# A change to a kernel

A Trainium2 kernel in raw Bass. Each change is traced through the code before it is run; then its result is given, and at the end why.

## The inputs

The reference program's inputs, by name, type and shape:

~~~text
x: float32 [8, 64, 512]
ctx_1024: float32 [8, 512, 512]
L0_xattn_Wg: float32 [512, 512]
L0_xattn_bg: float32 [512]
L0_xattn_Wo: float32 [512, 512]
L0_xattn_bo: float32 [512]
L0_attn_Wq: float32 [512, 512]
L0_attn_Wk: float32 [512, 512]
L0_attn_Wv: float32 [512, 512]
L0_attn_Wb: float32 [4, 512]
L0_attn_conv_q: float32 [512, 4]
L0_attn_conv_k: float32 [512, 4]
L0_attn_conv_v: float32 [512, 4]
L0_attn_fir_s: float32 [4, 128, 3]
L0_attn_fir_m: float32 [4, 128, 15]
L0_attn_fir_l: float32 [4, 128, 63]
L0_attn_gate_w: float32 [4, 5, 512]
L0_attn_gate_b: float32 [4, 5]
L0_attn_log_temp: float32 [4, 1]
L0_attn_eps_param: float32 [4, 1]
L0_attn_norm_w: float32 [128]
L0_attn_Wo: float32 [512, 512]
L0_ffn_gate_w: float32 [8, 512]
L0_ffn_gate_bias: float32 [8]
L0_ffn_w1: float32 [8, 512, 512]
L0_ffn_w3: float32 [8, 512, 512]
L0_ffn_w2: float32 [8, 512, 512]
L0_ffn_sw1: float32 [1024, 512]
L0_ffn_sw3: float32 [1024, 512]
L0_ffn_sw2: float32 [512, 1024]
~~~

## The kernel

This version passes the check below. Parts that the changes do not touch are left out, as marked.

~~~python
from contextlib import ExitStack
import numpy as np
import concourse.bass as bass
from concourse import mybir
P = 128
B, L, D = 8, 64, 512
TK = 512
H, DV = 4, 128
NT = B * L // P
PAIR = P // L
DC = D // P
NTOK = B * L
KS, KM, KL, KC = 3, 15, 63, 4
# ... lines 14 to 26 stand in the diff
R_BO = 0
R_GB = R_BO + D
R_TEMP = R_GB + H * NPROB
R_EPS = R_TEMP + H
R_RB = R_EPS + H
NROW = R_RB + NE
M_ID, M_STRICT, M_INCL, M_L1 = 0, 1, 2, 3
M_BEFORE = M_L1 + 1 + len(LEVELS)
# ... lines 35 to 37 left out
MINB = NTOK * TOPK // P
MAXB = -(-(MINB + NE - 1) // GB) * GB
K_THR = NMASK * P
K_NUM = K_THR + NTOK // P
# ... lines 42 to 44 left out
F32 = mybir.dt.float32
F32R = mybir.dt.float32r
I32 = mybir.dt.int32
# ... lines 48 to 56 stand in the diff
        def sem(name):
            return stack.enter_context(nc.semaphore(name))
        x = sb("x", [P, NT, D])
        xnT = sb("xnT", [P, DC, NTOK])
        early = sb("early", [P, 3, 2048])
        cols = sb("cols", [P, NCOL])
        rows = sb("rows", [P, NROW])
# ... lines 64 to 68 left out
        with ExitStack() as before:
            ring = sb("ring", [P, 4, 8192], held=before)
# ... lines 71 to 83 left out
        bank = [stack.enter_context(nc.psum_tensor(f"bank{i}", [P, 512], F32)) for i in range(8)]
        ident = masks[:, M_ID, :]
        ctxT = [ring[:, t, 0:4096].rearrange("p (b c k) -> p b c k", b=PAIR, c=DC) for t in range(NT)]
        ctx = [ring[:, t, 4096:8192].rearrange("p (b c d) -> p b c d", b=PAIR, c=TK // P) for t in range(NT)]
        wgT, wox, xn = part[:, 0], part[:, 1], part[:, 2]
        yT = early[:, 0, :].rearrange("p (c n) -> p c n", c=DC)
        probs_b = early[:, 1, 0:1024].rearrange("p (i n) -> p i n", i=2)
        probsT_b = early[:, 1, 1024:2048].rearrange("p (i n) -> p i n", i=2)
        oT_b = early[:, 2, 0:1024].rearrange("p (i n) -> p i n", i=2)
# ... lines 93 to 107 stand in the diff
        at = [0]
        def take(n):
            at[0] += n
# ... lines 111 to 117 left out
        mx, mc, nb, c0s, sm, rsm = (take(NT) for _ in range(6))
# ... lines 119 to 142 left out
        rw1, rw2 = (take(NT * NE).rearrange("p (t n) -> p t n", t=NT) for _ in range(2))
        rq = take(NT)
        ld_x = [sem(f"ld_x{t}") for t in range(NT)]
        ld_masks, ld_cols, ld_rows, ld_wg, ld_wox, ld_wqkv, ld_wod = (
            sem(n) for n in ("ld_masks", "ld_cols", "ld_rows", "ld_wg", "ld_wox", "ld_wqkv", "ld_wod"))
        ld_ctxT = [sem(f"ld_ctxT{t}") for t in range(NT)]
        ld_ctx = [sem(f"ld_ctx{t}") for t in range(NT)]
        ld_bg = sem("ld_bg")
        ld_raw = [sem(f"ld_raw{i}") for i in range(3)]
# ... lines 152 to 157 stand in the diff
                 "s_done", "bias_ready", "exp_done", "pT_done", "pT_ready",
                 "oT_done", "oT_ready", "proj_done", "x1_done", "gate_done", "gate_read", "gate_exp_wanted",
                 "gate_exp_done", "qkv_done", "lag0_done", "conv_done", "silu_done", "sq_done", "sumsq_done",
                 "vt_done", "bv_ready", "cc_ready", "ct_done", "ct_ready", "kb_done", "kb_ready", "kk_done",
                 "mt_ready", "at_done", "at_ready", "tt1_ready", "t1_done", "t1_ready", "lt_ready", "yl_done",
                 "yl_ready", "z_done", "zt_done", "t_upd", "tt_upd", "u_done", "u_ready", "o_done", "d_ready",
                 "bc_done", "weighted", "o_ready", "osq_ready", "osum_done", "m_done", "x2_done", "rout_done",
                 "rout_read", "rexp_wanted", "rexp_done", "h1_done", "h3_done", "fsilu_done", "wod_scaled",
                 "xr_hi", "xr_lo", "sel_ready", "pos_done", "expert_ready", "slot_ready",
# ... lines 167 to 174 stand in the diff
        def signal(ins, s):
            for_count[s.name] = for_count.get(s.name, 0) + 1
            ins.then_inc(s, 1)
            return for_count[s.name]
        def after(eng, ins, s):
            eng.wait_ge(s, signal(ins, s))
        def parts(which, r):
            if which == 0 and r % 2 == 1:
                return xe[:, 1].rearrange("p i c n -> p i (c n)")
# ... lines 184 to 192 stand in the diff
            eng.wait_ge(S["expert_ready"], 1)
            return eng.value_load(expert_i[0:1, MAXB + GB - 1:], min_val=MINB - GB, max_val=MAXB - GB)
        block = stack.enter_context(nc.Block())
        @block.sync
        def _(sp):
            sp.dma_start(x[:, 0], x_in[0]).then_inc(ld_x[0], 16)
            sp.dma_start(consts[:], masks_in).then_inc(ld_masks, 16)
            for t in range(1, NT):
                sp.dma_start(x[:, t], x_in[t]).then_inc(ld_x[t], 16)
            sp.dma_start(wgT, wg_in).then_inc(ld_wg, 16)
            sp.dma_start(cols[:], cols_in).then_inc(ld_cols, 16)
            sp.dma_start(rows[:], rows_in).then_inc(ld_rows, 16)
            sp.dma_start(bgrow, bg_in).then_inc(ld_bg, 16)
            for t in range(NT):
                sp.dma_start(ring[:, t, 0:4096], ctxT_in[t]).then_inc(ld_ctxT[t], 16)
                sp.dma_start(ring[:, t, 4096:8192], ctx_in[t]).then_inc(ld_ctx[t], 16)
                if t == 0:
                    sp.dma_start(wox, wox_in).then_inc(ld_wox, 16)
# ... lines 211 to 218 stand in the diff
                if isinstance(expert, int):
                    src = wffn_in[expert, :, 2048 * which:2048 * (which + 1)]
                else:
                    src = wffn_in[bass.ds(expert, 1), :, 2048 * which:2048 * (which + 1)]
                    src = src.rearrange("o p n -> (o p) n")
                sp.dma_start(early[:, which, :], src).then_inc(ld_raw[which], 16)
            for e in range(NSH):
                for which in range(3):
                    load(which, e, NE + e)
                    if e == 1 and which == 0:
                        sp.wait_ge(S["xr_lo"], 2 * NT)
                        sp.dma_start(iota[:], iota_in).then_inc(ld_iota, 16)
            last_group = first_of_last(sp)
# ... lines 232 to 241 left out
            for t in range(NT):
                sp.wait_ge(S["acc_done"], t + 1)
                sp.dma_start(out[t], x[:, t]).then_inc(stored, 16)
            sp.wait_ge(stored, 16 * NT)
        @block.gpsimd
        def _(pool):
# ... lines 248 to 250 left out
            def power(n, lo, width):
                pool.wait_ge(S["pow_wanted"], n)
                pool.tensor_tensor(rs_y[:, lo:lo + width], rs_in[:, lo:lo + width], half[:, 0:width],
                                   ALU.pow).then_inc(S["pow_done"], 1)
            for t in range(2 * NT):
                power(t + 1, t % NT, 1)
            power(2 * NT + 1, 0, 32)
            for l in range(len(LEVELS)):
                for h in range(H):
                    if l == 0:
                        pool.wait_ge(S["mt_ready"], h + 1)
                    else:
                        pool.wait_ge(S["yl_done"], H * (l - 1) + h + 1)
                    m = masks[:, M_L1 + 1 + l, :].unsqueeze(1).broadcast_to([P, NT, P])
                    pool.tensor_tensor(lt[:, h].rearrange("p (t n) -> p t n", t=NT),
                                       mt[:, h].rearrange("p (t n) -> p t n", t=NT), m,
                                       ALU.mult).then_inc(S["lt_ready"], 1)
            for h in range(H):
                pool.wait_ge(S["weighted"], NPROB * (h + 1))
                after(pool, pool.tensor_tensor(branch[0][:, h], branch[0][:, h], branch[1][:, h], ALU.add), pool_step)
                after(pool, pool.tensor_tensor(branch[2][:, h], branch[2][:, h], tm[:, h], ALU.add), pool_step)
                after(pool, pool.tensor_tensor(branch[0][:, h], branch[0][:, h], branch[2][:, h], ALU.add), pool_step)
                pool.tensor_tensor(branch[0][:, h], branch[0][:, h], vP[:, h], ALU.add).then_inc(S["o_ready"], 1)
# ... lines 274 to 289 left out
        def _(pe):
            def transpose_tile(layer, t):
# ... lines 292 to 298 left out
                last.then_inc(S["xT_done"], 1)
# ... lines 300 to 323 left out
            def values(t):
# ... lines 325 to 334 left out
                else:
                    pe.wait_ge(S["o_kept"], t - 1)
# ... lines 337 to 342 left out
            def turn_values(t):
                pe.wait_ge(S["o_kept"], t + 1)
# ... lines 345 to 349 left out
            def project(t):
# ... lines 351 to 359 left out
                last.then_inc(S["proj_done"], 1)
# ... lines 361 to 370 left out
            pe.wait_ge(S["o_kept"], NT)
# ... lines 372 to 389 left out
            for g in range(3 * H):
                j, h = g // H, g % H
                if g >= 3:
                    pe.wait_ge(S["conv_done"], g - 2)
                for c in range(DC):
                    last = pe.matmul(bank[5 + g % 3][:, :], wqkv[:, j, c, h * P:(h + 1) * P], xnT[:, c, :],
                                     start=(c == 0), stop=(c == DC - 1))
                last.then_inc(S["qkv_done"], 1)
# ... lines 398 to 401 left out
            for h in range(H):
                pe.wait_ge(S["silu_done"], h + 1)
                if h >= 2:
                    pe.wait_ge(S["bv_ready"], h - 1)
                for t in range(NT):
                    last = pe.transpose(bank[h % 2][:, t * P:(t + 1) * P], vP[:, h, t * P:(t + 1) * P], ident)
# ... lines 408 to 413 stand in the diff
            last.then_inc(S["ct_done"], 1)
            pe.wait_ge(S["ct_lo"], 1)
            def spread(dst, row):
                pick_row = ident_r[0:24, row:row + 1].broadcast_to([24, P])
                pe.wait_ge(S["identr_ready"], 1)
# ... lines 419 to 428 stand in the diff
                for t in range(NT):
                    s = slice(t * P, (t + 1) * P)
# ... lines 431 to 441 stand in the diff
                    s = slice(t * P, (t + 1) * P)
                    last = pe.transpose(bank[h][:, s], tt[:, h, s], ident)
                last.then_inc(S["t1_done"], 1)
            pe.wait_ge(S["at_ready"], H)
            for l in range(len(LEVELS)):
                final = l == len(LEVELS) - 1
# ... lines 448 to 460 left out
                for h in range(H):
# ... lines 462 to 467 left out
                    for t in range(NT):
                        s = slice(t * P, (t + 1) * P)
                        last = pe.matmul(bank[4 + 2 * (h % 2)][:, s], yy[:, h, s], tt[:, h, s], start=True, stop=True)
                    last.then_inc(S["zt_done"], 1)
                    if not final:
                        for t in range(NT):
                            s = slice(t * P, (t + 1) * P)
# ... lines 475 to 496 stand in the diff
                    s = slice(t * P, (t + 1) * P)
                    last = pe.matmul(bank[4 + h][:, s], yy[:, h, s], att[:, h, s], start=True, stop=True)
                last.then_inc(S["o_done"], 1)
            for n in range(H * NPROB):
# ... lines 501 to 504 left out
                spread(bank[n % 4][:, :], n).then_inc(S["bc_done"], 1)
# ... lines 506 to 519 left out
            pe.wait_ge(S["weighted"], H * NPROB)
# ... lines 521 to 536 left out
            def shared_up(e, f):
# ... lines 538 to 540 left out
                for j, name in ((0, "h1_done"), (1, "h3_done")):
                    w = use_piece(j, e, 0)
                    fs = slice(f * P, (f + 1) * P)
                    products(bank[2 * (n % 2) + j][:, :],
                             [(w[:, wi, c, fs], xe[:, 0, xi, c, :]) for wi, xi in ((0, 0), (0, 1), (1, 0))
                              for c in range(DC)]).then_inc(S[name], 1)
# ... lines 547 to 580 left out
            def gather(J):
                pe.wait_ge(S["pick_ready"], J + NT)
                for u in range(2 * DC):
                    c, i = u // 2, u % 2
                    if u >= 2:
                        pe.wait_ge(S["gx_ready"], 2 * DC // GB * J + u - 1)
# ... lines 587 to 591 left out
                pe.wait_ge(S["gx_ready"], 2 * DC // GB * J + 2 * DC - 1)
                for b in range(GB):
                    products(bank[2][:, 2 * NE * b:2 * NE * (b + 1)],
                             [(pick[:, t, b * P:(b + 1) * P], gate_r[:, t, :])
                              for t in range(NT)]).then_inc(S["gg_done"], 1)
            def routed_up(j, r, which, name):
                w = use_piece(which, NSH + j, r)
                bs = slice((r % GB) * P, (r % GB + 1) * P)
                if which == 0:
                    pe.wait_ge(S["fsilu_done"], NSH * FC + j)
                    if r % GB == 0:
                        pe.wait_ge(S["gg_ready"], j + GB)
# ... lines 604 to 615 left out
            def routed_down(j, r):
# ... lines 617 to 620 left out
                products(bank[3][:, :],
                         [(hTs[:, r % 2, hi, f * P:(f + 1) * P], w[:, wi, f, :]) for f in range(FC)
                          for hi, wi in ((0, 0), (0, 1), (1, 0))]).then_inc(S["ye_done"], 1)
            def give_back(j, r, final=False):
                pe.wait_ge(S["ye_lo"], j + 1)
                pe.wait_ge(S["back_ready"], j + 1)
                for t in range(NT):
                    last = products(bank[4 + t][:, :],
                                    [(back[:, r % 2, t * P:(t + 1) * P], yes[:, r % 2, i, :]) for i in range(2)],
                                    first=False, final=final)
                last.then_inc(S["c_done"], 1)
            def step(j, r):
# ... lines 633 to 644 left out
            with pe.Fori(0, last_group, GB) as done:
                J = done + GB
# ... lines 647 to 658 left out
        def _(act):
            def store_xnT(layer, t):
                act.wait_ge(S["xT_done"], layer * NT + t + 1)
                if layer == 1:
                    act.wait_ge(S["y_done"], NT)
                if layer == 2:
                    act.wait_ge(S["qkv_done"], 3 * H)
                act.activation(xnT[:, :, t * P:(t + 1) * P], bank[t % 2][:, :].rearrange("p (c n) -> p c n", c=DC),
                               ACT.Copy).then_inc(S["xnT_ready"], 1)
# ... lines 668 to 676 left out
            for t in range(NT):
# ... lines 678 to 682 left out
                act.activation(probsT_b[:, t % 2, :], bank[7][:, :], ACT.Copy).then_inc(S["pT_ready"], 1)
# ... lines 684 to 687 left out
                act.activation(o_b[:, t % 2, :], bank[t % 2][:, :], ACT.Copy,
                               scale=rsm[:, t:t + 1]).then_inc(S["o_kept"], 1)
            for t in range(NT):
                store_xnT(1, t)
            def gate_exp(n):
                act.wait_ge(S["gate_exp_wanted"], n)
                if n == 1:
                    after(act, act.activation(itemp, rows[:, R_TEMP:R_TEMP + H], ACT.Exp, scale=-1.0), act_step)
                    act.activation(beta, lg[:, :, 20:24], ACT.Exp, scale=-1.0).then_inc(S["gate_exp_done"], 1)
                else:
                    act.activation(gt, gt, ACT.Exp).then_inc(S["gate_exp_done"], 1)
            def lag0(g):
                act.wait_ge(S["qkv_done"], g + 1)
# ... lines 701 to 704 left out
                act.activation(plane[j][:, h], bank[5 + g % 3][:, :], ACT.Copy,
                               scale=cols[:, w:w + 1]).then_inc(S["lag0_done"], 1)
            def silu(g):
                j, h = g // H, g % H
                act.wait_ge(S["conv_done"], g + 1)
                act.activation(plane[j][:, h], plane[j][:, h], ACT.Silu).then_inc(S["silu_done"], 1)
                if j > 0:
                    i = g - H
                    act.wait_ge(S["silu_done"], g + 1)
# ... lines 714 to 717 left out
            for g in range(1, 3 * H):
                lag0(g)
                silu(g - 1)
# ... lines 721 to 728 stand in the diff
            for l in range(len(LEVELS)):
                for h in range(H):
                    n = H * l + h
                    act.wait_ge(S["yl_done"], n + 1)
# ... lines 733 to 749 stand in the diff
                act.activation(yy[:, h], bank[h][:, :], ACT.Copy).then_inc(S["u_ready"], 1)
            for h in range(H):
                act.wait_ge(S["o_done"], h + 1)
                act.activation(tm[:, h], bank[4 + h][:, :], ACT.Copy).then_inc(S["d_ready"], 1)
            for h in range(H):
# ... lines 755 to 757 left out
                act.activation(sq2[:, h % 2, :], branch[0][:, h], ACT.Square).then_inc(S["osq_ready"], 1)
            def high(which, n, r):
                act.wait_ge(ld_raw[which], 16 * (n + 1))
                act.activation(parts(which, r)[:, 0, :], early[:, which, :], ACT.Copy).then_inc(w_hi[which], 1)
# ... lines 762 to 766 left out
            for t in range(NT):
                act.wait_ge(S["xn_ready"], 2 * NT + t + 1)
                act.activation(xnr[:, 0, t, :], xn[:, t, :], ACT.Copy).then_inc(S["xr_hi"], 1)
                store_xnT(2, t)
                act.wait_ge(S["xnT_ready"], 2 * NT + t + 1)
                act.activation(xe[:, 0, 0, :, t * P:(t + 1) * P], xnT[:, :, t * P:(t + 1) * P],
                               ACT.Copy).then_inc(S["xr_hi"], 1)
# ... lines 774 to 784 left out
            for e in range(NSH):
                for f in range(FC):
# ... lines 787 to 791 left out
                    act.activation(xe[:, 1, 0, f, :], hraw[:, n % 2, :], ACT.Copy).then_inc(S["sh_hi"], 1)
# ... lines 793 to 814 left out
            def keep_gathered(J):
                for u in range(2 * DC):
                    act.wait_ge(S["gx_done"], 2 * DC // GB * J + u + 1)
                    act.activation(xe[:, 0, u % 2, u // 2, :], bank[2 + u % 2][:, :],
                                   ACT.Copy).then_inc(S["gx_ready"], 1)
                act.wait_ge(S["gg_done"], J + GB)
                if not isinstance(J, int):
                    act.wait_ge(S["gw_ready"], J)
                act.activation(gg, bank[2][:, 0:GB * 2 * NE], ACT.Copy).then_inc(S["gg_ready"], GB)
            def turned(j, r):
# ... lines 825 to 827 left out
                act.activation(hTs[:, r % 2, 0, :], bank[2][:, :], ACT.Copy).then_inc(S["hT_hi"], 1)
            def gated_output(j, r):
# ... lines 830 to 833 left out
                act.activation(yes[:, r % 2, 0, :], bank[3][:, :], ACT.Copy,
                               scale=gw[:, r % GB:r % GB + 1]).then_inc(S["ye_hi"], 1)
            def step(j, r, more=True):
# ... lines 837 to 850 left out
            with act.Fori(0, last_group, GB) as done:
                J = done + GB
# ... lines 853 to 862 left out
        def _(dve):
# ... lines 864 to 874 left out
            def begin_norm(t):
                do(dve.bn_stats(stats[:, t, :], x[:, t, :]))
                do(dve.bn_aggr(mv[:, t, :], stats[:, t, :]))
                dve.tensor_scalar(rs_in[:, t:t + 1], mv[:, t, 1:2], 1e-5, None, ALU.add).then_inc(S["pow_wanted"], 1)
            def end_norm(layer, t):
                rsqrt(rq[:, t:t + 1], t, 1)
                if layer >= 1:
                    dve.wait_ge(S["xT_done"], (layer - 1) * NT + t + 1)
                dve.tensor_scalar(xn[:, t, :], x[:, t, :], mv[:, t, 0:1], rq[:, t:t + 1], ALU.subtract,
                                  ALU.mult).then_inc(S["xn_ready"], 1)
# ... lines 885 to 897 left out
            dve.tensor_copy(ident_r[:], ident[:, 0:24]).then_inc(S["identr_ready"], 1)
            for t in range(NT):
                dve.wait_ge(S["y_done"], t + 1)
                dve.tensor_copy(yT[:, :, t * P:(t + 1) * P],
                                bank[2 + t % 2][:, :].rearrange("p (c n) -> p c n", c=DC)).then_inc(S["yT_ready"], 1)
# ... lines 903 to 912 left out
            def add_projection(t):
                dve.wait_ge(S["proj_done"], t + 1)
# ... lines 915 to 922 left out
            for t in range(NT):
# ... lines 924 to 928 left out
                if t >= 2:
                    dve.wait_ge(S["proj_done"], t - 1)
# ... lines 931 to 956 left out
            def gating_3():
                dve.wait_ge(S["gate_exp_done"], 2)
                do(dve.tensor_reduce(gtm, gth, AX, ALU.add))
                do(dve.reciprocal(gtm, gtm))
                do(dve.tensor_tensor(gth, gth, spreadm, ALU.mult))
                do(dve.tensor_scalar(epsc, rows[:, R_EPS:R_EPS + H], 0.0, 0.2, ALU.max, ALU.min))
                do(dve.tensor_scalar(epsm, epsc, -float(NPROB), 1.0, ALU.mult, ALU.add))
                for t in range(NT):
                    g3 = gt[:, t, :].rearrange("p (h n) -> p h n", h=H)
                    do(dve.tensor_tensor(g3, g3, epsm.unsqueeze(2).broadcast_to([P, H, NPROB]), ALU.mult))
                    do(dve.tensor_tensor(g3, g3, epsc.unsqueeze(2).broadcast_to([P, H, NPROB]), ALU.add))
            for h in range(H):
                dve.wait_ge(ld_wod, 16)
# ... lines 970 to 1010 stand in the diff
                for lag in range(1, KC):
                    w = C_CONV + (j * H + h) * KC + KC - 1 - lag
                    ins = lagged(plane[j][:, h], bank[5 + g % 3][:, :], cols[:, w:w + 1], lag)
                    if lag < KC - 1:
# ... lines 1015 to 1029 stand in the diff
                                  bank[h % 2][:, :].rearrange("p (t n) -> p t n", t=NT),
# ... lines 1031 to 1037 stand in the diff
                do(dve.tensor_tensor(cc[:, t, 20:24], beta[:, t, :], ktr3[:, t, 0:H], ALU.mult))
                do(dve.tensor_copy(cc[:, t, 0:20], gt[:, t, :]))
                ins = dve.tensor_tensor(cc[:, t, 3:20:NPROB], gt[:, t, 3:20:NPROB], ktr3[:, t, H:2 * H], ALU.mult)
                if t < NT - 1:
                    do(ins)
                else:
                    ins.then_inc(S["cc_ready"], 1)
            for h in range(H):
                if h == 0:
# ... lines 1047 to 1055 stand in the diff
                    s = slice(t * P, (t + 1) * P)
                    ins = dve.scalar_tensor_tensor(out=mt[:, h, s], in0=bank[h][:, s],
                                                   scalar=ktr[:, NT * h + t:NT * h + t + 1],
                                                   in1=masks[:, M_STRICT, :], op0=ALU.mult, op1=ALU.mult)
                    if t < NT - 1:
                        do(ins)
                    else:
                        after(dve, ins, S["mt_ready"])
                m1 = masks[:, M_L1, :].unsqueeze(1).broadcast_to([P, NT, P])
                eye = ident.unsqueeze(1).broadcast_to([P, NT, P])
                t3 = tt[:, h].rearrange("p (t n) -> p t n", t=NT)
                do(dve.tensor_tensor(t3, mt[:, h].rearrange("p (t n) -> p t n", t=NT), m1, ALU.mult))
                dve.tensor_tensor(t3, eye, t3, ALU.subtract).then_inc(S["tt1_ready"], 1)
            for h in range(H):
# ... lines 1070 to 1076 stand in the diff
                        do(ins)
                    else:
# ... lines 1079 to 1086 stand in the diff
                                          ALU.subtract).then_inc(S["t_upd"], 1)
# ... lines 1088 to 1097 stand in the diff
                        dve.wait_ge(S["d_ready"], h + 1)
                    dve.wait_ge(S["bc_done"], h * NPROB + i + 1)
                    dve.tensor_tensor(dst[:, h], dst[:, h], bank[(h * NPROB + i) % 4][:, :],
                                      ALU.mult).then_inc(S["weighted"], 1)
            def low(which, n, r):
                dve.wait_ge(w_hi[which], n + 1)
                split = parts(which, r)
                dve.tensor_tensor(split[:, 1, :], early[:, which, :], split[:, 0, :].bitcast(F32),
                                  ALU.subtract).then_inc(w_lo[which], 1)
            dve.wait_ge(S["osum_done"], H)
            after(dve, dve.tensor_scalar(rs_in[:, 0:16], bank[7][:, 0:16], 1.0 / DV, 1e-5, ALU.mult, ALU.add),
# ... lines 1109 to 1153 left out
            def product(n, r, b):
                dve.wait_ge(S["fsilu_done"], n + 1)
                dve.wait_ge(S["h3_done"], n + 1)
                dve.tensor_tensor(hraw[:, r % 2, :], sil[:], bank[b][:, :], ALU.mult).then_inc(S["prod_ready"], 1)
# ... lines 1158 to 1181 left out
            for k in range(TOPK):
                do(dve.tensor_tensor(rw1, hot[k], base, ALU.mult))
                ins = dve.tensor_reduce(slot[:, k, :], rw1, AX, ALU.add)
# ... lines 1185 to 1206 left out
            def find_owners(J):
                def own(ins, n):
                    ins.then_inc(S["turn_step"], 1)
                    dve.wait_ge(S["turn_step"], J + n)
# ... lines 1211 to 1216 left out
            def make_gate(j, r):
                if r % GB == 0:
                    dve.wait_ge(S["gg_ready"], j + GB)
                b = r % GB
                dve.tensor_tensor(gw2, gg[:, 2 * NE * b:2 * NE * (b + 1)].rearrange("p (i n) -> p i n", i=2),
                                  owner4[:, (r + 2) % GB, :].unsqueeze(1).broadcast_to([P, 2, NE]),
                                  ALU.mult).then_inc(S["gate_step"], 1)
                dve.wait_ge(S["gate_step"], j + 1)
                dve.tensor_reduce(gw[:, b:b + 1], gw2.rearrange("p i n -> p (i n)"), AX,
                                  ALU.add).then_inc(S["gw_ready"], 1)
            dve.wait_ge(ld_iota, 16)
            def make_pick(J, tiles):
                if 0 in tiles:
                    if not isinstance(J, int):
                        dve.wait_ge(S["gg_done"], J)
                    dve.tensor_scalar(slotg, slotg, -float(GB * P), None, ALU.add).then_inc(S["slotg_ready"], GB)
                    dve.wait_ge(S["slotg_ready"], J + GB)
                for t in tiles:
                    dve.tensor_scalar(pick[:, t, :], iota[:], slotg[:, 0, t:t + 1], None,
                                      ALU.is_equal).then_inc(S["pick_step"], 1)
                for t in tiles:
                    dve.wait_ge(S["pick_step"], J + t + 1)
                    dve.scalar_tensor_tensor(out=pick[:, t, :], in0=iota[:], scalar=slotg[:, 1, t:t + 1],
                                             in1=pick[:, t, :].bitcast(F32), op0=ALU.is_equal,
                                             op1=ALU.add).then_inc(S["pick_ready"], 1)
            def next_slots(J):
                dve.tensor_scalar(slots, slots, float(GB * P), None, ALU.add).then_inc(S["slots_step"], GB)
            def begin_back(J, r):
                if not isinstance(J, int):
                    dve.wait_ge(S["c_done"], J + r - 1)
                if r in (-2, 0):
                    dve.wait_ge(S["slots_step"], J + GB)
                dve.tensor_scalar(back[:, r % 2, :], planes[:, 0, :], slots[:, (r + 2) % GB:(r + 2) % GB + 1], None,
                                  ALU.is_equal).then_inc(S["back_step"], 1)
            def end_back(J, r):
                dve.wait_ge(S["back_step"], J + r + 1)
                dve.scalar_tensor_tensor(out=back[:, r % 2, :], in0=planes[:, 1, :],
                                         scalar=slots[:, (r + 2) % GB:(r + 2) % GB + 1],
                                         in1=back[:, r % 2, :].bitcast(F32), op0=ALU.is_equal,
                                         op1=ALU.add).then_inc(S["back_ready"], 1)
# ... lines 1257 to 1265 left out
            def step(J, r, more=True, picks=False):
# ... lines 1267 to 1297 left out
            with dve.Fori(0, last_group, GB) as done:
                J = done + GB
# ... lines 1300 to 1307 left out
            step(last_group + GB, -2)
            step(last_group + GB, -1, more=False)
# ... lines 1310 to 1312 left out
            for t in range(NT):
                dve.tensor_tensor(x[:, t, :], x[:, t, :], bank[4 + t][:, :], ALU.add).then_inc(S["acc_done"], 1)
def kernel(**inputs):
    import concourse.bacc as bacc
    from concourse.bass_utils import run_bass_kernel_spmd
    a = {k: np.asarray(v) for k, v in inputs.items()}
    def chunks(w):
        return w.reshape(-1, P, w.shape[1]).transpose(1, 0, 2).reshape(P, -1)
# ... lines 1321 to 1327 stand in the diff
                           chunks(wgate), chunks(a["L0_ffn_gate_w"].T)], axis=1)
    row = np.concatenate([a["L0_xattn_bo"], a["L0_attn_gate_b"].ravel(), a["L0_attn_log_temp"].ravel(),
                          a["L0_attn_eps_param"].ravel(), a["L0_ffn_gate_bias"]])
    w1 = list(a["L0_ffn_w1"]) + list(a["L0_ffn_sw1"].reshape(NSH, FF, D))
    w3 = list(a["L0_ffn_w3"]) + list(a["L0_ffn_sw3"].reshape(NSH, FF, D))
    w2 = list(a["L0_ffn_w2"]) + list(a["L0_ffn_sw2"].reshape(D, NSH, FF).transpose(1, 0, 2))
    i, j = np.meshgrid(np.arange(P), np.arange(P), indexing="ij")
    same = i // L == j // L
    merge = [(i // (2 * m) == j // (2 * m)) & (i // m % 2 == 0) & (j // m % 2 == 1) for m in (1,) + LEVELS]
    masks = np.stack([i == j, same & (i < j), same & (i <= j)] + merge + [i < j], axis=1).reshape(P, -1)
    row_no = np.arange(P)[:, None]
    masks = np.concatenate([masks, np.broadcast_to(P * np.arange(NT), (P, NT)),
# ... lines 1340 to 1342 left out
    arrays = {
        "x_in": a["x"].reshape(NT, P, D),
        "ctx_in": by_tile,
        "ctxT_in": byT,
        "wg_in": chunks(a["L0_xattn_Wg"].T).reshape(P, DC, D),
        "wox_in": chunks(a["L0_xattn_Wo"]).reshape(P, DC, D),
        "wqkv_in": np.concatenate([chunks(a[f"L0_attn_W{s}"].T) for s in "vkq"], axis=1),
        "wod_in": chunks(a["L0_attn_Wo"].T),
        "wffn_in": np.stack([np.concatenate([chunks(p.T), chunks(q.T), chunks(r.T)], axis=1)
                             for p, q, r in zip(w1, w3, w2)]),
        "cols_in": cols,
        "rows_in": np.broadcast_to(row, (P, NROW)),
# ... lines 1355 to 1360 stand in the diff
    args = [nc.dram_tensor(k, v.shape, mybir.dt.from_np(v.dtype), kind="ExternalInput").ap() for k, v in arrays.items()]
    args.append(nc.dram_tensor("out", (NT, P, D), F32, kind="ExternalOutput").ap())
    perceiver_block(nc, *args)
    r = run_bass_kernel_spmd(nc, [arrays], core_ids=[0])
    return r.results[0]["out"].reshape(B, L, D)
~~~

## The check

Each version is built for the chip and then run in the instruction-level simulator with its race detector on. The run must end, and the outputs must be finite and agree with the reference within bounds. A version can fail by a data race, a semaphore race, a deadlock, NaN or inf, wrong values, a read of memory that it has not written, or a refusal by the build. The simulator fills memory that was never written with NaN and refuses most reads of bytes that still belong to an earlier tile. The race detector takes semaphore waits and drains, with what follows from them, as order. Queue order serves between TensorE's matmuls and transposes, except in the row-tile case below; on another engine it does not order a compute instruction's write after an earlier compute instruction's read, whatever the distance. It also counts as data races, when nothing orders them, two engines on one PSUM bank and 32-partition quadrant, reads included; two matmuls from different row tiles of one tiling mode into one bank and quadrant; and two Pool instructions in which different Q7 cores both read or both write the same 16 partitions, the cores being counted from each operand's start partition. A wait on an engine's compute instruction covers its earlier compute instructions. Most reads of SBUF or PSUM bytes last written under another tensor's name are refused, padding included.

## Change 1, to the kernel above

~~~diff
--- before.py
+++ after.py
@@ -14,13 +14,16 @@
 NE, NSH, FF = 8, 2, 512
 NX = NE + NSH
 FC = FF // P
-LAGS_PE = 16
-FIR_PACE = 6
+STK = 4
+NL, NM = -(-KL // STK), -(-KM // STK)
+FW = NL + NM
+CG = P // STK
+FIRN = STK * FW * CG
 LEVELS = (2, 4, 8, 16, 32)
 NPROB = 5
 C_CONV = 0
 C_FIR = C_CONV + 3 * H * KC
-C_NORM = C_FIR + H * (KS + KM + KL)
+C_NORM = C_FIR + H * KS
 C_GATE = C_NORM + 1
 C_ROUT = C_GATE + DC * 24
 NCOL = C_ROUT + DC * NE
@@ -48,9 +51,8 @@
 ALU = mybir.AluOpType
 ACT = mybir.ActivationFunctionType
 AX = mybir.AxisListType.X
-FIRS = ((KS, 0), (KM, KS), (KL, KS + KM))
 def perceiver_block(nc, x_in, ctx_in, ctxT_in, wg_in, wox_in, wqkv_in, wod_in, wffn_in, cols_in, rows_in,
-                    masks_in, iota_in, bg_in, out):
+                    masks_in, iota_in, bg_in, firw_in, out):
     with ExitStack() as stack:
         def sb(name, shape, dt=F32, held=stack):
             return held.enter_context(nc.sbuf_tensor(name, shape, dt))
@@ -93,15 +95,20 @@
         o_b = early[:, 2, 1024:2048].rearrange("p (i n) -> p i n", i=2)
         bgrow, bgprod = o_b[:, 0, :], o_b[:, 1, :]
         sq_b = early[:, 2, 1024:2048].rearrange("p (i n) -> p i n", i=2)
-        wqkv = ring[:, 0, 0:6144].rearrange("p (j c n) -> p j c n", j=3, c=DC)
-        wod = ring[:, 0, 6144:8192].rearrange("p (h n) -> p h n", h=H)
-        vP, kP, qP, kbP = (ring[:, 1, 2048 * i:2048 * i + 2048].rearrange("p (h n) -> p h n", h=H) for i in range(4))
+        flat = ring[:, :, :].rearrange("p t n -> p (t n)")
+        wqkv = flat[:, 0:6144].rearrange("p (j c n) -> p j c n", j=3, c=DC)
+        wod = flat[:, 6144:8192].rearrange("p (h n) -> p h n", h=H)
+        vP, kP, qP, kbP, mt, lt, tt, att, tm, yy, bv = (
+            flat[:, 8192 + 2048 * i:8192 + 2048 * (i + 1)].rearrange("p (h n) -> p h n", h=H) for i in range(11))
         plane = [vP, kP, qP]
-        mt, lt, tt, att = (ring[:, 2, 2048 * i:2048 * i + 2048].rearrange("p (h n) -> p h n", h=H) for i in range(4))
-        tm, yy, bv = (ring[:, 3, 2048 * i:2048 * i + 2048].rearrange("p (h n) -> p h n", h=H) for i in range(3))
-        sq2 = ring[:, 3, 6144:7168].rearrange("p (i n) -> p i n", i=2)
+        sq2 = flat[:, 30720:31744].rearrange("p (i n) -> p i n", i=2)
         ct = back[0:24]
-        diag = rows[:, R_BO:R_BO + 512].rearrange("p (i n) -> p i n", i=4)
+        firw = [flat[:, FIRN * i:FIRN * (i + 1)].rearrange("p (g m n) -> p g m n", g=STK, m=FW) for i in range(2)]
+        eflat = early[:, :, :].rearrange("p i n -> p (i n)")
+        stack_f = [eflat[:, 2048 * i:2048 * (i + 1)].rearrange("p (g n) -> p g n", g=STK) for i in range(2)]
+        stacked = [v.rearrange("p g (b l) -> p g b l", b=B) for v in stack_f]
+        def by_batch(v):
+            return v.rearrange("p (b l) -> p b l", b=B)
         turn_numbers = consts[:, K_TURN:K_TURN + GB]
         slots = consts[:, K_SLOT:K_SLOT + GB]
         branch = [part[:, i] for i in range(3)]
@@ -152,6 +159,8 @@
         w_hi = [sem(f"w_hi{i}") for i in range(3)]
         w_lo = [sem(f"w_lo{i}") for i in range(3)]
         ld_iota = sem("ld_iota")
+        ld_firw = [sem(f"ld_firw{h}") for h in range(H)]
+        ld_stack = [sem(f"ld_stack{h}") for h in range(H)]
         stored = sem("stored")
         dve_step, act_step, pool_step = sem("dve_step"), sem("act_step"), sem("pool_step")
         names = ("pow_wanted", "pow_done", "pool_consts", "xn_ready", "xT_done", "xnT_ready", "y_done", "yT_ready",
@@ -167,8 +176,7 @@
                  "plane_done", "plane_ready", "prod_ready", "sh_hi", "sh_lo", "sd_done", "pick_ready", "gx_done",
                  "gx_ready", "hr_done", "hT_hi", "hT_lo", "ye_done", "gw_ready", "ye_hi", "ye_lo", "back_ready",
                  "c_done", "acc_done", "c0_ready", "identr_ready", "rs_ready", "pv_done",
-                 "o_kept", "ct_lo", "fir_even", "fir_odd", "firpe_kept", "firpe_added", "diag_ready",
-                 "diag_used", "gg_done", "gg_ready", "turn_step", "slots_step", "gate_step", "pick_step", "back_step",
+                 "o_kept", "ct_lo", "fir_short", "fir_done", "fir_kept", "stack_ready", "gg_done", "gg_ready", "turn_step", "slots_step", "gate_step", "pick_step", "back_step",
                  "slotg_ready")
         S = {n: sem(n) for n in names}
         for_count = {}
@@ -184,9 +192,6 @@
             return wsp[:, (2, 3, r % 2)[which]]
         def piece(which, r):
             return parts(which, r).rearrange("p i (c n) -> p i c n", c=DC)
-        def fir_diags(n):
-            steps = H * len(LEVELS)
-            return range(H * LAGS_PE * n // steps, H * LAGS_PE * (n + 1) // steps)
         def expert_of(eng, j):
             return eng.value_load(expert_i[0:1, bass.ds(j, 1)], min_val=0, max_val=NE - 1)
         def first_of_last(eng):
@@ -211,8 +216,30 @@
             sp.wait_ge(S["oT_done"], 1)
             sp.dma_start(ring[:, 0, 0:6144], wqkv_in).then_inc(ld_wqkv, 16)
             sp.dma_start(ring[:, 0, 6144:8192], wod_in).then_inc(ld_wod, 16)
+            def build_stack(h):
+                sp.wait_ge(S["silu_done"], h + 1)
+                if h == 0:
+                    sp.wait_ge(S["proj_done"], NT)
+                if h >= 2:
+                    sp.wait_ge(S["fir_done"], 2 * (h - 1))
+                for j in range(STK):
+                    for g in range(STK):
+                        sp.dma_start(stack_f[h % 2][CG * j:CG * (j + 1), g, j:NTOK],
+                                     vP[CG * g:CG * (g + 1), h, 0:NTOK - j]).then_inc(ld_stack[h], 16)
+            def load_firw(h):
+                if h < 2:
+                    sp.wait_ge(S["qkv_done"], 3 * H)
+                sp.dma_start(flat[:, FIRN * (h % 2):FIRN * (h % 2 + 1)], firw_in[h]).then_inc(ld_firw[h], 16)
+            build_stack(0)
+            build_stack(1)
+            load_firw(0)
+            load_firw(1)
+            build_stack(2)
+            load_firw(2)
+            build_stack(3)
+            load_firw(3)
+            sp.wait_ge(S["fir_done"], 2 * H)
             sp.wait_ge(S["sumsq_done"], 2 * H)
-            sp.wait_ge(S["proj_done"], NT)
             def load(which, n, expert):
                 if not isinstance(n, int) or n >= 1:
                     sp.wait_ge(w_lo[which], n)
@@ -408,6 +435,22 @@
                 last.then_inc(S["vt_done"], 1)
             sumsq(2 * H - 2)
             sumsq(2 * H - 1)
+            def fir_rounds(h, lo, hi):
+                for n in range(lo, hi):
+                    m = n if n < NL else n - NL
+                    if n == 0:
+                        pe.wait_ge(S["stack_ready"], (STK - 1) * (h + 1))
+                        pe.wait_ge(ld_firw[h], 16)
+                    if m == 0:
+                        pe.wait_ge(S["fir_kept"], 2 * h + (0 if n == 0 else 1))
+                    for g in range(STK):
+                        d = by_batch(bank[7][CG * g:CG * (g + 1), :])[:, :, STK * m:L]
+                        v = stacked[h % 2][:, g, :, 0:L - STK * m]
+                        last = pe.matmul(d, firw[h % 2][:, g, n, :], v, start=(m == 0), stop=(n in (NL - 1, FW - 1)))
+                    if n in (NL - 1, FW - 1):
+                        last.then_inc(S["fir_done"], 1)
+            pe.wait_ge(S["conv_done"], 3 * H)
+            fir_rounds(0, 0, FW)
             pe.wait_ge(S["cc_ready"], 1)
             for t in range(NT):
                 last = pe.transpose(bank[3][0:24, t * P:(t + 1) * P], cc[:, t, :], ident)
@@ -419,10 +462,9 @@
                 pe.matmul(dst, pick_row, ct[:, 0, :], start=True, stop=False)
                 return pe.matmul(dst, pick_row, ct[:, 1, :], start=False, stop=True)
             for h in range(H):
-                pe.wait_ge(S["conv_done"], 3 * H)
-                if h >= 3:
-                    pe.wait_ge(S["kb_ready"], h - 2)
-                spread(bank[5 + h % 3][:, :], H * NPROB + h).then_inc(S["kb_done"], 1)
+                if h >= 2:
+                    pe.wait_ge(S["kb_ready"], h - 1)
+                spread(bank[5 + h % 2][:, :], H * NPROB + h).then_inc(S["kb_done"], 1)
             pe.wait_ge(S["bv_ready"], H)
             for h in range(H):
                 pe.wait_ge(S["kb_ready"], h + 1)
@@ -431,11 +473,16 @@
                     last = pe.matmul(bank[h][:, s], kP[:, h, s], kbP[:, h, s], start=True, stop=True)
                 last.then_inc(S["kk_done"], 1)
             pe.wait_ge(S["kb_ready"], H)
-            for h in range(H):
+            def att_product(h):
                 for t in range(NT):
                     s = slice(t * P, (t + 1) * P)
-                    last = pe.matmul(bank[4 + h][:, s], kP[:, h, s], qP[:, h, s], start=True, stop=True)
+                    last = pe.matmul(bank[4 + h % 3][:, s], kP[:, h, s], qP[:, h, s], start=True, stop=True)
                 last.then_inc(S["at_done"], 1)
+            for h in range(3):
+                att_product(h)
+            fir_rounds(1, 0, FW)
+            pe.wait_ge(S["at_ready"], 1)
+            att_product(3)
             for h in range(H):
                 pe.wait_ge(S["tt1_ready"], h + 1)
                 for t in range(NT):
@@ -475,22 +522,15 @@
                             last = pe.matmul(bank[3 + 2 * (h % 2)][:, s], tt[:, h, s], yy[:, h, s],
                                              start=True, stop=True)
                         last.then_inc(S["z_done"], 1)
-                    for k in fir_diags(n):
-                        hh, lag = k // LAGS_PE, k % LAGS_PE + 1
-                        if lag == 1 and hh > 0:
-                            pe.wait_ge(S["firpe_kept"], hh)
-                        pe.wait_ge(S["diag_ready"], k + 1)
-                        d = bank[7][:, :].rearrange("p (b l) -> p b l", b=B)[:, :, lag:L]
-                        v = vP[:, hh].rearrange("p (b l) -> p b l", b=B)[:, :, 0:L - lag]
-                        last = pe.matmul(d, diag[:, k % 4, :], v, start=(lag == 1), stop=(lag == LAGS_PE))
-                        last.then_inc(S["diag_used"], 1)
+                    steps = H * len(LEVELS) // 2
+                    fir_rounds(2 + n // steps, FW * (n % steps) // steps, FW * (n % steps + 1) // steps)
             for h in range(H):
                 pe.wait_ge(S["tt_upd"], H * (len(LEVELS) - 1) + h + 1)
                 for t in range(NT):
                     s = slice(t * P, (t + 1) * P)
                     last = pe.matmul(bank[h][:, s], tt[:, h, s], bv[:, h, s], start=True, stop=True)
                 last.then_inc(S["u_done"], 1)
-            pe.wait_ge(S["firpe_kept"], H)
+            pe.wait_ge(S["fir_kept"], 2 * H)
             for h in range(H):
                 pe.wait_ge(S["u_ready"], h + 1)
                 for t in range(NT):
@@ -721,8 +761,16 @@
                 if g in (H + 2, H + 3):
                     gate_exp(g - H - 1)
             silu(3 * H - 1)
+            def keep_fir(h, i):
+                act.wait_ge(S["fir_done"], 2 * h + 1 + i)
+                act.activation(branch[2 - i][:, h], bank[7][:, :], ACT.Copy).then_inc(S["fir_kept"], 1)
+            act.wait_ge(S["xT_done"], 2 * NT)
+            keep_fir(0, 0)
+            keep_fir(0, 1)
             act.wait_ge(S["ct_done"], 1)
             act.activation(ct[:, 0, :], bank[3][0:24, :], ACT.Copy).then_inc(S["ct_ready"], 1)
+            keep_fir(1, 0)
+            keep_fir(1, 1)
             for h in range(H):
                 act.wait_ge(S["t1_done"], h + 1)
                 act.activation(tm[:, h], bank[h][:, :], ACT.Copy).then_inc(S["t1_ready"], 1)
@@ -733,17 +781,11 @@
                     if l >= 1:
                         act.wait_ge(S["z_done"], n - H + 1)
                     act.activation(yy[:, h], bank[n % 3][:, :], ACT.Copy).then_inc(S["yl_ready"], 1)
-                    for k in fir_diags(n):
-                        hh, lag = k // LAGS_PE, k % LAGS_PE + 1
-                        w = C_FIR + hh * (KS + KM + KL) + KS + KM + KL - 1 - lag
-                        if k >= 4:
-                            act.wait_ge(S["diag_used"], k - 3)
-                        act.activation(diag[:, k % 4, :], ident, ACT.Copy,
-                                       scale=cols[:, w:w + 1]).then_inc(S["diag_ready"], 1)
-                        if lag == LAGS_PE:
-                            act.wait_ge(S["diag_used"], k + 1)
-                            act.wait_ge(S["kk_done"], H)
-                            act.activation(kbP[:, hh], bank[7][:, :], ACT.Copy).then_inc(S["firpe_kept"], 1)
+                    steps = H * len(LEVELS) // 2
+                    if FW * (n % steps) // steps < NL <= FW * (n % steps + 1) // steps:
+                        keep_fir(2 + n // steps, 0)
+                    if n % steps == steps - 1:
+                        keep_fir(2 + n // steps, 1)
             for h in range(H):
                 act.wait_ge(S["u_done"], h + 1)
                 act.wait_ge(S["zt_done"], H * len(LEVELS))
@@ -970,41 +1012,25 @@
                 dve.tensor_scalar(wod[:, h, :], wod[:, h, :], cols[:, C_NORM:C_NORM + 1], None,
                                   ALU.mult).then_inc(S["wod_scaled"], 1)
             def lagged(dst, src, w, lag):
-                d = dst.rearrange("p (b l) -> p b l", b=B)[:, :, lag:L]
-                s = src.rearrange("p (b l) -> p b l", b=B)[:, :, 0:L - lag]
+                d, s = by_batch(dst)[:, :, lag:L], by_batch(src)[:, :, 0:L - lag]
                 return dve.scalar_tensor_tensor(out=d, in0=s, scalar=w, in1=d, op0=ALU.mult, op1=ALU.add)
-            def fir_steps(step, heads):
-                n = 0
-                dve.wait_ge(S["xT_done"], 2 * NT)
-                for h in heads:
-                    dve.wait_ge(S["silu_done"], h + 1)
-                    for i, (taps, off) in enumerate(FIRS):
-                        w0 = C_FIR + h * (KS + KM + KL) + off
-                        for lag in range(taps):
-                            if i == 2 and 1 <= lag <= LAGS_PE:
-                                continue
-                            if n:
-                                dve.wait_ge(step, n)
-                            w = cols[:, w0 + taps - 1 - lag:w0 + taps - lag]
-                            if lag == 0:
-                                ins = dve.tensor_scalar(branch[i][:, h], vP[:, h], w, None, ALU.mult)
-                            else:
-                                ins = lagged(branch[i][:, h], vP[:, h], w, lag)
-                            ins.then_inc(step, 1)
-                            n += 1
-                            yield
-                    fir_end[h] = (step, n)
-            fir_end = {}
-            streams = [fir_steps(S["fir_even"], (0, 2)), fir_steps(S["fir_odd"], (1, 3))]
-            def fir(n):
-                for _ in range(n):
-                    for stream in streams:
-                        next(stream, None)
-            def add_fir_pe(h):
-                dve.wait_ge(S["firpe_kept"], h + 1)
-                dve.wait_ge(*fir_end[h])
-                d, src = (v.rearrange("p (b l) -> p b l", b=B)[:, :, 1:] for v in (branch[2][:, h], kbP[:, h]))
-                dve.tensor_tensor(d, d, src, ALU.add).then_inc(S["firpe_added"], 1)
+            def fir_short(n):
+                lag, h = n // H, n % H
+                w = C_FIR + h * KS + KS - 1 - lag
+                if n == 0:
+                    dve.wait_ge(S["xT_done"], 2 * NT)
+                    dve.wait_ge(S["silu_done"], H)
+                if lag:
+                    dve.wait_ge(S["fir_short"], n - H + 1)
+                    ins = lagged(branch[0][:, h], vP[:, h], cols[:, w:w + 1], lag)
+                else:
+                    ins = dve.tensor_scalar(branch[0][:, h], vP[:, h], cols[:, w:w + 1], None, ALU.mult)
+                ins.then_inc(S["fir_short"], 1)
+            def clear_heads(h):
+                dve.wait_ge(ld_stack[h], 16 * STK * STK)
+                for j in range(1, STK):
+                    heads = stack_f[h % 2][CG * j:CG * (j + 1)].rearrange("p g (b l) -> p (g b) l", b=B)
+                    dve.memset(heads[:, :, 0:j], 0.0).then_inc(S["stack_ready"], 1)
             for g in range(3 * H):
                 j, h = g // H, g % H
                 dve.wait_ge(S["lag0_done"], g + 1)
@@ -1015,15 +1041,14 @@
                         do(ins)
                     else:
                         ins.then_inc(S["conv_done"], 1)
-                if g >= 3:
-                    fir(1)
+                if g == 2 * H + 2:
+                    clear_heads(0)
                 if g == H + 1:
                     gating_1()
                 if g == H + 2:
                     gating_2()
                 if g == H + 3:
                     gating_3()
-            fir(4)
             for h in range(H):
                 dve.wait_ge(S["vt_done"], h + 1)
                 dve.tensor_tensor(bv[:, h].rearrange("p (t n) -> p t n", t=NT),
@@ -1031,7 +1056,7 @@
                                   beta[:, :, h:h + 1].broadcast_to([P, NT, P]), ALU.mult).then_inc(S["bv_ready"], 1)
             dve.wait_ge(S["sumsq_done"], 2 * H)
             after(dve, dve.tensor_scalar(rs_in[:, 0:32], bank[4][:, 256:288], 1e-6, None, ALU.add), S["pow_wanted"])
-            fir(5)
+            clear_heads(1)
             rsqrt(ktr, 0, 32)
             ktr3 = ktr.rearrange("p (i t) -> p t i", t=NT)
             for t in range(NT):
@@ -1047,9 +1072,8 @@
                     dve.wait_ge(S["ct_ready"], 1)
                     dve.tensor_tensor(ct[:, 1, :], bank[3][0:24, :], ct[:, 0, :].bitcast(F32),
                                       ALU.subtract).then_inc(S["ct_lo"], 1)
-                    fir(2)
                 dve.wait_ge(S["kb_done"], h + 1)
-                dve.tensor_tensor(kbP[:, h], kP[:, h], bank[5 + h % 3][:, :], ALU.mult).then_inc(S["kb_ready"], 1)
+                dve.tensor_tensor(kbP[:, h], kP[:, h], bank[5 + h % 2][:, :], ALU.mult).then_inc(S["kb_ready"], 1)
             for h in range(H):
                 dve.wait_ge(S["kk_done"], h + 1)
                 for t in range(NT):
@@ -1070,7 +1094,7 @@
                 dve.wait_ge(S["at_done"], h + 1)
                 for t in range(NT):
                     s = slice(t * P, (t + 1) * P)
-                    ins = dve.scalar_tensor_tensor(out=att[:, h, s], in0=bank[4 + h][:, s],
+                    ins = dve.scalar_tensor_tensor(out=att[:, h, s], in0=bank[4 + h % 3][:, s],
                                                    scalar=ktr[:, NT * h + t:NT * h + t + 1],
                                                    in1=masks[:, M_INCL, :], op0=ALU.mult, op1=ALU.mult)
                     if t < NT - 1:
@@ -1079,8 +1103,11 @@
                         ins.then_inc(S["at_ready"], 1)
             for l in range(len(LEVELS)):
                 for h in range(H):
-                    fir(FIR_PACE)
                     n = H * l + h
+                    if n in (0, 8):
+                        clear_heads(2 + n // 8)
+                    if n < KS * H:
+                        fir_short(n)
                     if l < len(LEVELS) - 1:
                         dve.wait_ge(S["z_done"], n + 1)
                         dve.tensor_tensor(tm[:, h], tm[:, h], bank[3 + 2 * (h % 2)][:, :],
@@ -1088,10 +1115,8 @@
                     dve.wait_ge(S["zt_done"], n + 1)
                     dve.tensor_tensor(tt[:, h], tt[:, h], bank[4 + 2 * (h % 2)][:, :],
                                       ALU.subtract).then_inc(S["tt_upd"], 1)
-            fir(10 ** 6)
-            for h in range(H):
-                add_fir_pe(h)
-            dve.wait_ge(S["firpe_added"], H)
+            dve.wait_ge(S["fir_short"], KS * H)
+            dve.wait_ge(S["fir_kept"], 2 * H)
             for h in range(H):
                 for i, dst in enumerate((branch[0], branch[1], branch[2], tm, vP)):
                     if i == 3:
@@ -1321,7 +1346,13 @@
     ctx = a["ctx_1024"]
     by_tile = ctx.reshape(NT, PAIR, TK // P, P, D).transpose(0, 3, 1, 2, 4).reshape(NT, P, -1)
     byT = ctx.transpose(0, 2, 1).reshape(NT, PAIR, DC, P, TK).transpose(0, 3, 1, 2, 4).reshape(NT, P, -1)
-    fir = np.concatenate([a[f"L0_attn_fir_{s}"].transpose(1, 0, 2) for s in "sml"], axis=2)
+    fir = a["L0_attn_fir_s"].transpose(1, 0, 2)
+    firw = np.zeros((H, STK, CG, STK, FW, CG), np.float32)
+    for name, first, taps in (("l", 0, KL), ("m", NL, KM)):
+        f = a[f"L0_attn_fir_{name}"].reshape(H, STK, CG, taps)
+        for lag in range(taps):
+            for c in range(CG):
+                firw[:, lag % STK, c, :, first + lag // STK, c] = f[:, :, c, taps - 1 - lag]
     conv = np.stack([a[f"L0_attn_conv_{s}"].reshape(H, P, KC) for s in "vkq"]).transpose(2, 0, 1, 3)
     wgate = np.concatenate([a["L0_attn_gate_w"].reshape(H * NPROB, D), a["L0_attn_Wb"]]).T
     cols = np.concatenate([conv.reshape(P, -1), fir.reshape(P, -1), a["L0_attn_norm_w"].reshape(P, 1),
@@ -1355,6 +1386,7 @@
         "masks_in": masks,
         "iota_in": np.broadcast_to(np.arange(512, dtype=np.float32), (P, 512)),
         "bg_in": np.broadcast_to(a["L0_xattn_bg"], (P, D)),
+        "firw_in": firw.reshape(H, P, FIRN),
     }
     arrays = {k: np.ascontiguousarray(v) for k, v in arrays.items()}
     nc = bacc.Bacc("TRN2", target_bir_lowering=False, num_devices=1)
~~~

### Trace

1. The diff in order.
- Constants: STK=4, NL=16, NM=4, FW=20, CG=32, FIRN=4·20·32=2560. The FIR columns of `cols` shrink to H·KS.
- Argument `firw_in` is added.
- Views: `ring` becomes `flat`; `firw[0..1]`, `stack_f[0..1]` and `stacked` are new; `diag` goes.
- Semaphores: `ld_firw[4]`, `ld_stack[4]`, `fir_short`, `fir_done`, `fir_kept` and `stack_ready` come in; six go.
- SP: `build_stack`, `load_firw`, and new waits before `load`.
- PE: `fir_rounds` on bank 7, the kb spread on banks 5 and 6, att on banks 4 to 6.
- ACT: `keep_fir` replaces the diagonals.
- DVE: `fir_short` and `clear_heads` replace the streams and `add_fir_pe`.
- Host: `fir` holds only "s"; `firw` is built.

2. Views. `flat[:, 8192 + 2048*i ...]` for i=0..10 gives vP at 8192, mt at 16384, tm at 24576 and bv ending at 30720. `sq2` is 30720:31744, which is 3·8192+6144, as before. The two `firw` slots take 0:5120, inside the old wqkv range 0:6144, so wod at 6144 is untouched. `stack_f` takes eflat 0:4096, which is early[:,0] and early[:,1]; `sq_b` in early[:,2] is outside.

3. Does `build_stack(0)` overwrite live yT? It waits `silu_done` 1 and `proj_done` NT. PE's last yT and probsT reads precede the last projection. `silu_done` comes from ACT after a DVE `conv_done`, so earlier ACT and DVE accesses to early are covered too. `build_stack(1)` follows on the same SP queue, with those waits already met. Closed.

4. Is every stack byte written before PE reads it? DMA (j,g) writes partitions 32j..32j+31, columns j:512. For j=1..3, columns 0:j of batch 0 remain, and `clear_heads` memsets `heads[:, :, 0:j]` for all 32 (g,b) pairs. That also replaces values shifted across batch borders. The DVE wait is `16 * STK * STK` = 256, the full total of 16 DMAs, so no partial count can satisfy it. The three memsets raise `stack_ready` by 3, and PE waits 3(h+1): 3, 6, 9, 12. The j=0 group, which has no memset, is covered through DVE's DMA wait. Memsets start at partitions 32, 64 and 96. Closed.

5. Slot reuse. `build_stack(2)` waits `fir_done` 2, so head 0 is finished; `build_stack(3)` waits 4. `load_firw(2)` and `load_firw(3)` follow them in SP order. The first two weight loads wait `qkv_done` 3H=12, after which PE no longer reads wqkv. The FFN loads wait `fir_done` 8, covering both stack slots, and `sumsq_done` for `sq_b`. The DMA reads of vP finish before the final DVE multiplication into vP, because DVE itself waited on every `ld_stack[h]`.

6. Arithmetic. Partition 32j+c of group g holds v[32g+c] delayed by j. Round m writes columns 4m..63 from stack columns 0..63-4m, so lag = 4m+j. The host writes `firw[:, lag % STK, c, :, first + lag // STK, c]` with tap `taps-1-lag`; axis 3 is g, matching "p (g m n)". For KL=63, lag 63 (j=3, m=15) keeps zero; for KM=15, lag 15 does. Those zeros multiply finite data. The last long round has N=8·4=32, the first N=512. Wrong head bytes would matter, but step 4 supplies them.

7. PSUM flags. Each g writes its own quadrant, partitions 32g..32g+31, with `start=(m == 0)`. The Trainium skill's PSUM page says on trn2 `first_mm` clears only the bank × quadrants written, so the four open groups are independent. Round m=0 writes all 512 columns before the narrower rounds add. All have K=128 from partition 0, hence one row tile. The tensor-engine page gives 0/32/64/96 as column tiles selected by the output start, so g=3 at 96 is legal by that page. Legal as far as stated.

8. Bank 7 ownership. Qkv used it at g=2,5,8,11; `pe.wait_ge(S["conv_done"], 3 * H)` comes before `fir_rounds(0)`. Short and long results share it: n=0 waits `fir_kept` 2h, n=16 waits 2h+1. `keep_fir(h,i)` waits 2h+1+i. At h=0 the wait is for value 0, which is met at once. The spread now uses 5+h%2: h=2 waits `kb_ready` 1 for bank 5, h=3 waits 2 for bank 6. The att products use 4,5,6,4; the fourth waits `at_ready` 1, so DVE has read bank 4. Banks 5 and 6 were released by `kb_ready` H. The levels use 0..6. `o_done` for h=3 uses bank 7 after `fir_kept` 8.

9. Could the new PE position deadlock? `fir_rounds(0)` needs `stack_ready` 3. DVE reaches `clear_heads(0)` at g=10; it needs `silu_done` 1 and projections only. ACT gets past silu(11) because DVE continues to conv 12, then runs keep_fir(0,0) and (0,1). Next PE makes ct; ACT copies it, then waits `fir_done` 3. PE passes kb, kk and three att products using DVE alone, then runs head 1, whose `clear_heads(1)` DVE issued before rsqrt. `at_ready` 1 needs DVE's mt, tt1 and att(0), none needing ACT's t1 copies. No cycle.

10. Level loop. steps=10, two rounds per n. For n=0 rounds are 0,1; n=7 rounds 14,15 end the long filter and 14<16<=16 makes ACT keep it; n=8 waits `fir_kept` 5; n=9 ends at round 19 and ACT keeps the medium one. n=10 starts head 3 with `fir_kept` 6; n=17 and n=19 end it. Could ACT at n block PE at n? ACT issues `yl_ready` for n first, then waits on PE. PE lines 448 to 460 and 462 to 467 are left out; the removed code also had ACT wait on `diag_used` of the same step at k=15 (n=4), so the dependency shape exists there. DVE clears head 2 at n=0 and head 3 at n=8, ahead of its first use at n=10; neither DMA awaits a level result.

11. The short filter. n=0..11, lag=n//4; lag≥1 waits `fir_short` n-3, which is exactly the completion of head h's preceding lag (index n-4). Column C_FIR+3h+2-lag matches `fir.reshape(P,-1)` from (P,H,3). `branch[0]` was wgT; `xT_done` 8 covers its PE reads. `keep_fir` puts long in branch[2] and medium in branch[1], matching the former FIRS order; wox and xn there are retired by `xT_done` 8. Final waits 12 and 8 precede weighting.

12. Semaphores: a net six more; each counter is raised by one engine, and each DMA semaphore is waited at its full total. `cols` shrinks, so space does not grow. Removed `firpe_added` and `kk_done` waits guarded kbP, which is no longer overwritten.

13. No fault was found. The riskiest access is PE's read of the stacked heads, closed by `pe.wait_ge(S["stack_ready"], (STK - 1) * (h + 1))`; next is bank 7 shared over quadrants, closed by the `fir_kept` wait at m==0. Residual doubt lies in left-out PE lines and the builder's treatment of fp32 column tiles. The forecast is a pass.

Verdict before the run: it passes the check (chance of passing: 83 in 100).

### Result

The version passed the check. It also gave the right result on a Trainium2 chip.

## Why change 1 passed

A near version failed with a data race:

~~~text
RaceCondition: Serialization hazard (Pool instruction with Q7 core 0 writing SBUF partitions 32-47 then Pool instruction with Q7 core 2 writing SBUF partitions 32-47): the earlier instruction is Pool instruction #19 and engine Pool is only synchronized with Pool instructions through #15 when the current instruction issues; two Q7 cores both reading, or both writing, the same 16 SBUF partitions at the same time can corrupt data and hang the Pool engine (seen on trn2 hardware). Make the Pool engine wait for the earlier instruction's completion before it issues the current one.
Earlier instruction:
[cut]
~~~

From that version to this one:

~~~diff
--- before.py
+++ after.py
@@ -282,15 +282,6 @@
             for t in range(2 * NT):
                 power(t + 1, t % NT, 1)
-            def clear_heads(h):
-                pool.wait_ge(ld_stack[h], 16 * STK * STK)
-                for j in range(1, STK):
-                    pool.memset(stack_f[h % 2][CG * j:CG * (j + 1)].rearrange("p g (b l) -> p (g b) l", b=B)[:, :, 0:j],
-                                0.0).then_inc(S["stack_ready"], 1)
-            clear_heads(0)
-            clear_heads(1)
             power(2 * NT + 1, 0, 32)
             for l in range(len(LEVELS)):
-                if l < 4 and l % 2 == 0:
-                    clear_heads(2 + l // 2)
                 for h in range(H):
                     if l == 0:
@@ -1036,4 +1027,9 @@
                     ins = dve.tensor_scalar(branch[0][:, h], vP[:, h], cols[:, w:w + 1], None, ALU.mult)
                 ins.then_inc(S["fir_short"], 1)
+            def clear_heads(h):
+                dve.wait_ge(ld_stack[h], 16 * STK * STK)
+                for j in range(1, STK):
+                    heads = stack_f[h % 2][CG * j:CG * (j + 1)].rearrange("p g (b l) -> p (g b) l", b=B)
+                    dve.memset(heads[:, :, 0:j], 0.0).then_inc(S["stack_ready"], 1)
             for g in range(3 * H):
                 j, h = g // H, g % H
@@ -1046,4 +1042,6 @@
                     else:
                         ins.then_inc(S["conv_done"], 1)
+                if g == 2 * H + 2:
+                    clear_heads(0)
                 if g == H + 1:
                     gating_1()
@@ -1059,4 +1057,5 @@
             dve.wait_ge(S["sumsq_done"], 2 * H)
             after(dve, dve.tensor_scalar(rs_in[:, 0:32], bank[4][:, 256:288], 1e-6, None, ALU.add), S["pow_wanted"])
+            clear_heads(1)
             rsqrt(ktr, 0, 32)
             ktr3 = ktr.rearrange("p (i t) -> p t i", t=NT)
@@ -1106,4 +1105,6 @@
                 for h in range(H):
                     n = H * l + h
+                    if n in (0, 8):
+                        clear_heads(2 + n // 8)
                     if n < KS * H:
                         fir_short(n)
~~~

The easiest place to break was the zeroing of the shifted heads: memsets that start at partitions 32, 64 and 96. In this version `dve.memset(heads[:, :, 0:j], 0.0).then_inc(S["stack_ready"], 1)` runs them on the Vector engine, and PE waits `(STK - 1) * (h + 1)` before it reads the stack.

The near version issued the same memsets from Pool. There the cores count from the operand's start, so the one with j=1 has core 0 writing 32-47. A Pool instruction that starts at partition 0 has core 2 writing 32-47. The message names exactly this pair of cores. Its earlier instruction is likely a j=1 memset and its later one likely `power(2 * NT + 1, 0, 32)`; the text names neither. The `pow_wanted` wait in that `power` call follows DVE, not the completion of Pool's own memsets: `stack_ready` was awaited by PE only, hence "only synchronized with Pool instructions through #15". The deciding rule comes from the message and the stated check; the Trainium skill's GPSIMD page adds that consecutive Pool instructions are no barrier between cores.

Otherwise, bank 7 is kept right by `pe.wait_ge(S["fir_kept"], 2 * h + (0 if n == 0 else 1))`, and the quadrants' open groups by the `has_written` clearing per bank and quadrant.

The trace in hindsight. The forecast was right. Steps 4, 7 and 8 carried it: head bytes, quadrant groups, bank 7.

Step 8 is false in "Short and long results share it": `FW = NL + NM` puts long and medium in bank 7, while the short filter runs on DVE. Step 12 is false in saying that the removed `firpe_added` wait guarded kbP: `add_fir_pe` raised it on the add into `branch[2]`, and the wait ordered that add before the weighting; of the two, it is the `kk_done` wait that guarded kbP against being overwritten. None of these changes the outcome.

Step 4 noted starts 32, 64 and 96 but never said why the issuing engine matters. Step 10 leaned partly on left-out PE lines, and step 3 on the unseen order of the last projection. The result settles the doubt about fp32 column tiles at start 96, in the build, the simulator and on the chip.

To carry over. When small writes starting at partition 32, 64 or 96 are added, check which engine issues them: on Pool, each needs a completion wait or an explicit drain before a later Pool instruction with another start partition writes the same 16 partitions through another core.
